# A change to a kernel

A Trainium2 kernel in Tile. Each change is traced through the code before it is run; then its result is given, and at the end why.

## The inputs

From the reference program:

~~~python
kernel_name = 'mk_pixart_seq_d1_seqx_r2_67aa4b'
~~~

The reference program's inputs, by name, type and shape:

~~~text
x: float32 [16, 1024, 512]
ctx_1024: float32 [16, 64, 512]
cond_1024: float32 [16, 512]
L0_xcond_Wq: float32 [512, 512]
L0_xcond_bq: float32 [512]
L0_xcond_Wkv: float32 [512, 1024]
L0_xcond_bkv: float32 [1024]
L0_xcond_Wp: float32 [512, 512]
L0_xcond_bp: float32 [512]
L0_xcond_Wss_q: float32 [512, 1024]
L0_xcond_bss_q: float32 [1024]
L0_xcond_Wss_kv: float32 [512, 1024]
L0_xcond_bss_kv: float32 [1024]
~~~

## The kernel

This version passes the check below. Parts that the changes do not touch are left out, as marked.

~~~python
import math
from contextlib import ExitStack
import concourse.bass as bass
import concourse.tile as tile
from concourse import mybir
from concourse._compat import with_exitstack
from concourse.masks import make_identity
F32 = mybir.dt.float32
AF = mybir.ActivationFunctionType
ALU = mybir.AluOpType
AX = mybir.AxisListType
PSUM = bass.MemoryType.PSUM
P = 128
EPS = 1e-5
@with_exitstack
def cross_attention_block(
    ctx: ExitStack,
    tc: tile.TileContext,
    x: bass.AP,
    context: bass.AP,
    cond: bass.AP,
    w_q: bass.AP,
# ... lines 23 to 28 left out
    b_ss_q: bass.AP,
    w_ss_kv: bass.AP,
    b_ss_kv: bass.AP,
    out: bass.AP,
):
    nc = tc.nc
    B, LQ, H = x.shape
    LKV = context.shape[1]
    NH = 16
    DH = H // NH
    NC = H // P
    HPC = P // DH
    TB = 512
    NT = TB // P
    BPB = LQ // TB
    NB = B * BPB
    NJ = TB // 32
    HK = LKV // 2
    SCALE = 1.0 / math.sqrt(DH)
    assert H == 512 and 2 * LKV == P and BPB == 2 and NC == 4 and HPC == 4 and B == 16
    const = ctx.enter_context(tc.tile_pool(name="const", bufs=1))
    xpool = ctx.enter_context(tc.tile_pool(name="xpool", bufs=2))
    hpool = ctx.enter_context(tc.tile_pool(name="hpool", bufs=1))
    qpool = ctx.enter_context(tc.tile_pool(name="qpool", bufs=2))
    big = ctx.enter_context(tc.tile_pool(name="big", bufs=1))
    rpool = ctx.enter_context(tc.tile_pool(name="rpool", bufs=1))
    opool = ctx.enter_context(tc.tile_pool(name="opool", bufs=1))
    kvpool = ctx.enter_context(tc.tile_pool(name="kvpool", bufs=1))
    wpool = ctx.enter_context(tc.tile_pool(name="wpool", bufs=1))
    dram = ctx.enter_context(tc.tile_pool(name="dram", bufs=2, space=bass.MemoryType.DRAM))
    small = ctx.enter_context(tc.tile_pool(name="small", bufs=3))
    ps_s = ctx.enter_context(tc.tile_pool(name="ps_s", bufs=2, space=PSUM))
    ps_m = ctx.enter_context(tc.tile_pool(name="ps_m", bufs=1, space=PSUM))
# ... lines 62 to 64 left out
    def bank(name, k=None):
        if k is None:
            k = ring.pop(0)
            ring.append(k)
        return ps_m.tile([P, TB], F32, tag=f"mm{k}", name=name)
    early = opool.tile([P, NC, TB], F32, tag="ot", name="early").rearrange("p c n -> p (c n)")
    room = [0]
    def early_tile(p, n):
        room[0] += n
        return early[:p, room[0] - n : room[0]]
# ... lines 75 to 77 left out
    def rows_of(a, i):
        b, s = divmod(i, BPB)
        return a[b, s * TB : (s + 1) * TB, :].rearrange("(t p) h -> p t h", p=P)
    GROUPS = {"A": 0, "B": 1}
    PER = B // len(GROUPS)
    def load_x(i, ts=None):
        t = x_tiles[i] if ts and ts[0] else xpool.tile([P, NT, H], F32, tag="x", name=f"x_{i}")
        if i in GROUPS:
            b = GROUPS[i] * PER
            rows = context[b : b + PER].rearrange("b k h -> (b k) h")
            src = rows.rearrange("(t p) h -> p t h", p=P)
        else:
            src = rows_of(x, i)
        if ts is None:
            nc.sync.dma_start(t, src)
        else:
            for k in ts:
                nc.sync.dma_start(t[:, k, :], src[:, k, :])
        x_tiles[i] = t
    def load_residual(i):
        tag = "r" if i < NB - 1 else "x"
        r = xpool.tile([P, NT, H], F32, tag=tag, name=f"r_{i}")
        nc.sync.dma_start(r, rows_of(x, i))
        r_tiles[i] = r
    w_ss = {}
    SS_HOMES = {
        ("kv", 0): (big, "big0"),
        ("kv", 1): (big, "big1"),
        ("q", 0): (rpool, "spread"),
        ("q", 1): (qpool, "wq"),
    }
    def load_scale_shift(name, w, j, h):
        if h == 0:
            pool, tag = SS_HOMES[name, j]
            w_ss[name, j] = pool.tile([P, NC, H], F32, tag=tag, name=f"wss_{name}_{j}")
        at = h * H + j * (H // 2)
        nc.sync.dma_start(
            w_ss[name, j][:, :, h * (H // 2) : (h + 1) * (H // 2)],
            w[:, at : at + H // 2].rearrange("(c p) o -> p c o", p=P),
        )
    NBR = 6 * NC
    brow = early_tile(NBR, P)
    def load_biases():
        at = 0
        for src, n in ((b_ss_q, 2 * NC), (b_ss_kv, 2 * NC), (b_q, NC), (b_kv[0:H], NC)):
            nc.gpsimd.dma_start(brow[at : at + n, :], src.rearrange("(r f) -> r f", f=P))
            at += n
    w_k_sb = big.tile([P, NC, H], F32, tag="big3", name="w_k_sb")
    wv_sums = xpool.tile([P, 4, NC // 2, H // 2], F32, tag="r", name="wv_sums")
    w_v_sb = xpool.tile([P, NC, H], F32, tag="r", name="w_v_sb")
    def load_context_weights(j, m, k):
        t = (w_k_sb, w_v_sb)[j]
        half = H // 2
        at = j * H + m * half
        nc.sync.dma_start(
            t[:, 2 * k : 2 * k + 2, m * half : (m + 1) * half],
            w_kv[k * half : (k + 1) * half, at : at + half].rearrange("(c p) o -> p c o", p=P),
        )
    w_q_sb = const.tile([P, NC, H], F32, name="w_q_sb")
    def load_query_weights():
        nc.sync.dma_start(w_q_sb, w_q.rearrange("(c p) o -> p c o", p=P))
    b_v_sb = opool.tile([P, H], F32, tag="s1", name="b_v_sb")
    def load_value_bias():
        b = b_kv[H : 2 * H].rearrange("(o h) -> o h", o=1)
        nc.sync.dma_start(b_v_sb, b.to_broadcast([P, H]))
    b_p_sb = const.tile([P, H], F32, name="b_p_sb")
    w_p_sb = const.tile([P, NC, H], F32, name="w_p_sb")
    def load_projection_bias():
        nc.sync.dma_start(b_p_sb, b_p.rearrange("(o h) -> o h", o=1).to_broadcast([P, H]))
    def load_projection():
        nc.sync.dma_start(w_p_sb, w_p.rearrange("(c p) o -> p c o", p=P))
    ident = const.tile([P, P], F32, name="ident")
    make_identity(nc, ident)
    load_biases()
    eps_sb = const.tile([P, 1], F32, name="eps_sb")
    nc.vector.memset(eps_sb, EPS)
    ln_half = const.tile([P, 1], F32, name="ln_half")
    nc.vector.memset(ln_half, -math.log(2.0))
    BW = 32
    WARM = 36
    silu_t = early_tile(P, NC * BW).rearrange("p (c b) -> p c b", c=NC)
    nc.vector.memset(silu_t, 0.0)
    pc = bank("pc", 0)
    for c in range(NC):
        nc.tensor.transpose(
            pc[:, c * B : (c + 1) * B], c_sb[:, c * P : (c + 1) * P], ident[:B, :B]
        )
    pcv = pc[:, : NC * B].rearrange("p (c b) -> p c b", c=NC)
    den = early_tile(P, NC * B).rearrange("p (c b) -> p c b", c=NC)
    nc.scalar.activation(den, pcv, AF.Exp, scale=-1.0)
    nc.vector.tensor_scalar_add(den, den, 1.0)
    nc.vector.reciprocal(den, den)
    nc.vector.tensor_tensor(silu_t[:, :, :B], pcv, den, ALU.mult)
    bias_t = const.tile([P, NBR], F32, name="bias_t")
    bq_t = bias_t[:, 4 * NC : 5 * NC]
    bk_t = bias_t[:, 5 * NC : 6 * NC]
    def biases():
        pb = bank("pb", 1)
        nc.tensor.transpose(pb[:, :NBR], brow, ident[:NBR, :NBR])
        nc.vector.tensor_copy(bias_t, pb[:, :NBR])
        ones = bias_t[:, : 4 * NC].rearrange("p (n h c) -> p n h c", n=2, h=2)[:, :, 0, :]
        nc.vector.tensor_scalar_add(ones, ones, 1.0)
    ss, pss_tiles = {}, {}
    spares = {}
    def spare(name, half):
        if half == 0:
            spares[name] = ps_s.tile([P, 2, TB], F32, tag="s", name=name)
        return spares[name][:, half, :]
    def scale_shift_rows(name, h, e):
        if h == 0 and e == 0:
            pss_tiles[name] = [bank(f"ps{k}_kv", 2 + k) if name == "kv" else spare("ss_q", k) for k in range(2)]
        pss = pss_tiles[name][0]
        for c in range(NC):
            for p in (2 * e, 2 * e + 1):
                nc.tensor.matmul(
                    pss[32 * p : 32 * p + 32, h * P : (h + 1) * P],
                    lhsT=silu_t[:, c, :],
                    rhs=w_ss[name, h][:, c, p * P : (p + 1) * P],
                    start=(c == 0),
                    stop=(c == NC - 1),
                    skip_group_check=True,
                )
    ssr = {}
    def scale_shift_taken(name, h, n=1):
        ssr[name, h] = early_tile(P, n * P)
        nc.vector.tensor_copy(ssr[name, h], pss_tiles[name][0][:, h * P : (h + n) * P])
    def scale_shift(name, off, h, n=1):
        rows = ssr.pop((name, h))
        pst = pss_tiles[name][1]
        if h == 0:
            ss[name] = const.tile([P, 2 * NC, BW], F32, name=f"ss_{name}")
        for k in range(n):
            j = h + k
            nc.tensor.transpose(
                pst[:, j * P : (j + 1) * P], rows[:, k * P : (k + 1) * P], ident
            )
        for j in range(h, h + n):
            both_ = ss[name].rearrange("p (e j c) b -> p e j c b", e=2, j=2)[:, :, j]
            bias = bias_t[:, off : off + 2 * NC].rearrange("p (e j c) -> p e j c", e=2, j=2)
            nc.vector.tensor_tensor(
                both_,
                pst[:, j * P : (j + 1) * P].rearrange("p (e c b) -> p e c b", e=2, c=2),
                bias[:, :, j].unsqueeze(3).to_broadcast([P, 2, 2, BW]),
                ALU.add,
            )
    def row_stats(mv, r):
        bs = small.tile([P, 6], F32, tag="bs", name="bs")
        nc.vector.bn_stats(bs, r)
        nc.vector.bn_aggr(mv, bs)
    def rstd_of(mv, n, apart):
        rstd = small.tile([P, 2, n], F32, tag="rstdq", name="rstdq")
        work = small.tile([P, 4, n], F32, tag="workq", name="workq")
        half, w, ve, minus = (work[:, k, :] for k in range(4))
        mean, var = mv[:, :, 0], mv[:, :, 1]
        nc.scalar.activation(half, var, AF.Ln, bias=eps_sb)
        nc.scalar.activation(half, half, AF.Exp, scale=-0.5, bias=ln_half)
        if apart:
            nc.scalar.activation(w, half, AF.Square, scale=2.0)
            nc.scalar.activation(ve, var, AF.Identity, bias=eps_sb)
            nc.scalar.mul(minus, mean, -1.0)
            nc.gpsimd.tensor_tensor(w, ve, w, ALU.mult)
            nc.gpsimd.tensor_scalar(w, w, -1.0, 3.0, ALU.mult, ALU.add)
            nc.gpsimd.tensor_tensor(rstd[:, 0, :], w, half, ALU.mult)
            nc.gpsimd.tensor_tensor(rstd[:, 1, :], rstd[:, 0, :], minus, ALU.mult)
        else:
            tt = nc.vector.scalar_tensor_tensor
            tt(w, half, -4.0, half, ALU.mult, ALU.mult)
            tt(w, var, EPS, w, ALU.add, ALU.mult)
            tt(rstd[:, 0, :], w, 3.0, half, ALU.add, ALU.mult)
            tt(rstd[:, 1, :], rstd[:, 0, :], -1.0, mean, ALU.mult, ALU.mult)
        return rstd
    q_mv, q_rstd = {}, {}
    def q_stats(i, ts=range(NT)):
        if ts[0] == 0:
            q_mv[i] = small.tile([P, NT, 2], F32, tag="mvq", name=f"mvq_{i}")
        for t in ts:
            row_stats(q_mv[i][:, t, :], x_tiles[i][:, t, :])
    def q_scale(i, h=None):
        if h is None:
            q_rstd[i] = rstd_of(q_mv.pop(i), NT, True)
        else:
            q_rstd[i, h] = rstd_of(q_mv[i][:, 2 * h : 2 * h + 2], 2, False)
    def normalise(dst, src, rstd, j):
        nc.scalar.activation(
            dst, src, AF.Identity, bias=rstd[:, 1, j : j + 1], scale=rstd[:, 0, j : j + 1]
        )
    def hidden(i, ts):
        for t in ts:
            row = x_tiles[i][:, t, :]
            if i != "A":
                normalise(row, row, q_rstd[i], t)
                continue
            rstd, j = q_rstd[i, t // 2], t % 2
            if j == 0:
                nc.vector.tensor_scalar(
                    row, row, rstd[:, 0, j : j + 1], rstd[:, 1, j : j + 1], ALU.mult, ALU.add
                )
            else:
                normalise(row, row, rstd, j)
    def residual(i, ts=range(NT)):
        for t in ts:
            nc.gpsimd.tensor_add(r_tiles[i][:, t, :], r_tiles[i][:, t, :], b_p_sb)
    k_tiles, v_tiles = {}, {}
    xt_tiles, qt_tiles, ht_tiles = {}, {}, {}
    def turn(i, ts):
        if ts[0] == 0:
            ht_tiles[i] = hpool.tile([P, 4, NC, NT, 32], F32, tag="ht", name=f"ht_{i}")
        for t in ts:
            nc.vector.transpose(
                ht_tiles[i][:, :, :, t, :].rearrange("p k c b -> p c k b"),
                x_tiles[i][:, t, :].rearrange("p (c k b) -> p c k b", c=NC, k=4),
            )
        if ts[-1] == NT - 1:
            x_tiles.pop(i)
    def features_tile(i):
        if i in GROUPS:
            pool, tag = (big, "big0") if i == "A" else (qpool, "vb")
            t = pool.tile([P, NC, TB], F32, tag=tag, name=f"xk_{i}", bufs=1)
        else:
            t = qpool.tile([P, 4, NC, NT * 32], F32, tag="xt", name=f"xt_{i}")
        xt_tiles[i] = t
        return t
    def move(i, two=False, ks=range(4)):
        if ks[0] == 0:
            features_tile(i)
        ht, xt = ht_tiles[i], xt_tiles[i]
        if ks[-1] == 3:
            ht_tiles.pop(i)
        for k in ks:
            for g in range(4):
                (nc.gpsimd if two and g % 2 else nc.sync).dma_start(
                    xt[32 * k : 32 * k + 32, g],
                    ht[32 * g : 32 * g + 32, k].rearrange("p c t b -> p c (t b)"),
                )
    def turned_features(i, t):
        if t == 0:
            features_tile(i)
        if t < 2:
            spares[i, t] = ps_s.tile([P, 2, TB], F32, tag="s", name=f"pxk_{i}_{t}")
        turned[i, t] = spares[i, t % 2][:, t // 2, :]
        for c in range(NC):
            nc.tensor.transpose(
                turned[i, t][:, c * P : (c + 1) * P], x_tiles[i][:, t, c * P : (c + 1) * P], ident
            )
        if t == NT - 1:
            x_tiles.pop(i)
    turned = {}
    def modulated(i, k, n, eng):
        t = 2 * n if eng is nc.vector else 2 * n + 1
        for c in (2 * k, 2 * k + 1):
            for j in range(2):
                b = GROUPS[i] * PER + 2 * t + j
                at = c * P + j * LKV
                src = turned[i, t][:, at : at + LKV]
                dst = xt_tiles[i][:, c, t * P + j * LKV : t * P + (j + 1) * LKV]
                scale = ss["kv"][:, c, b : b + 1]
                shift = ss["kv"][:, NC + c, b : b + 1]
                if eng is nc.vector:
                    eng.tensor_scalar(dst, src, scale, shift, ALU.mult, ALU.add)
                else:
                    eng.activation(dst, src, AF.Identity, scale=scale, bias=shift)
    pxt = []
    def turned_products():
        features_tile(0)
        pxt.extend(spare(f"pxt_{c // 2}", c % 2) for c in range(NC))
        for t in range(NT):
            for c in range(NC):
                nc.tensor.transpose(
                    pxt[c][:, t * P : (t + 1) * P], x_tiles[0][:, t, c * P : (c + 1) * P], ident
                )
        x_tiles.pop(0)
    def turned_scaled(c):
        nc.scalar.activation(
            xt_tiles[0][:, :, c].rearrange("p g (t b) -> p t g b", t=NT),
            pxt[c].rearrange("p (t g b) -> p t g b", t=NT, g=4),
            AF.Identity,
            scale=ss["q"][:, c, 0:1],
            bias=ss["q"][:, NC + c, 0:1],
        )
    def scale_features(i, cs=range(NC)):
        xt, b = xt_tiles[i], i // BPB
        for c in cs:
            nc.scalar.activation(
                xt[:, :, c, :],
                xt[:, :, c, :],
                AF.Identity,
                scale=ss["q"][:, c, b : b + 1],
                bias=ss["q"][:, NC + c, b : b + 1],
            )
    HO, HT, HC = H // 2, TB // 2, NC // 2
    wsums, xsums = {}, {}
    def column_half(w, m, k):
        return w[:, k * HC : (k + 1) * HC, m * HO : (m + 1) * HO]
    def column_sums(name, w, tile_, steps=range(4), eng=nc.gpsimd):
        t = wsums[name] = tile_
        for k in steps:
            a, b, op = (
                (column_half(w, 1, 0), column_half(w, 1, 1), ALU.add),
                (t[:, 0], column_half(w, 0, 0), ALU.subtract),
                (column_half(w, 0, 0), column_half(w, 1, 0), ALU.subtract),
                (column_half(w, 0, 1), t[:, 1], ALU.subtract),
            )[k]
            eng.tensor_tensor(t[:, k], a, b, op)
    def feature_half(i, k, n):
        if i in GROUPS:
            return xt_tiles[i][:, k * HC : (k + 1) * HC, n * HT : (n + 1) * HT]
        return xt_tiles[i][:, 2 * n : 2 * n + 2, k * HC : (k + 1) * HC, :]
    def feature_sums(i, eng=nc.gpsimd, steps=range(4)):
        if i in GROUPS:
            if i not in xsums:
                pool, tag = (big, "big1") if i == "A" else (opool, "ot")
                xsums[i] = pool.tile([P, 4, HC, HT], F32, tag=tag, name=f"xk_sums_{i}")
        else:
            if "q" not in xsums:
                xsums["q"] = qpool.tile([P, 4, 2, HC, P], F32, tag="wq", name="xt_sums")
            xsums[i] = xsums["q"]
        t = xsums[i]
        b12 = feature_half(i, 0, 1)
        for k in steps:
            dst, a, b = (
                (t[:, 0], feature_half(i, 1, 1), b12),
                (b12, b12, feature_half(i, 0, 0)),
                (t[:, 1], feature_half(i, 1, 1), b12),
                (t[:, 2], feature_half(i, 1, 0), t[:, 1]),
            )[k]
            eng.tensor_tensor(dst, a, b, ALU.subtract)
    CONTEXT_BANKS = {
        ("A", "k"): (0, 1),
# ... lines 406 to 410 left out
    def operands(i, name, n):
        w, ws, t = {"q": w_q_sb, "k": w_k_sb, "v": w_v_sb}[name], wsums.get(name), xsums.get(i)
        return {
            1: lambda: (column_half(w, 0, 0), feature_half(i, 0, 0)),
            2: lambda: (column_half(w, 0, 1), feature_half(i, 1, 0)),
            3: lambda: (ws[:, 3], feature_half(i, 1, 1)),
            4: lambda: (column_half(w, 1, 1), t[:, 2]),
            5: lambda: (ws[:, 0], feature_half(i, 0, 1)),
            6: lambda: (ws[:, 1], t[:, 1]),
            7: lambda: (ws[:, 2], t[:, 0]),
        }[n]()
    def seven(i, name, n, banks):
# ... lines 423 to 425 left out
        if new:
            qa[name, k] = bank(f"p{name}_{i}_{n}", banks[k])
        acc_ = qa[name, k]
        for m in range(2):
# ... lines 430 to 446 left out
    def seed(i, name, banks):
        qa[name, 1] = bank(f"p{name}_{i}_2", banks[1])
        nc.scalar.copy(qa[name, 1], qa[name, 0])
    OUTS = {1: (0, 0, 0), 2: (1, 0, 0), 6: (0, 1, 0), 7: (1, 1, 1), 3: (0, 0, 1)}
    ADDS = {2: (1, 0, 0), 5: (0, 1, 1), 4: (1, 1, 0)}
    def query_product(i, n):
        seven(i, "q", n, (0, 1))
    def query_seed(i):
        seed(i, "q", (0, 1))
    def places(dst, name, h, k, o):
        pq = qa[name, k][:, o % 2 * HT : (o % 2 + 1) * HT]
        dst = dst[:, o, :].rearrange("p (t g b) -> p g t b", t=NT, g=4)
        return (
            pq.rearrange("p (g t b) -> p g t b", g=2, t=NT),
            dst[:, 2 * h : 2 * h + 2],
        )
    def query_out(i, n):
        k, m, h = OUTS[n]
        if n == 2:
            qt_tiles[i] = qpool.tile([P, NC, TB], F32, tag="qt", name=f"qt_{i}", bufs=1)
        for o in (2 * m, 2 * m + 1):
            src, dst = places(qt_tiles[i], "q", h, k, o)
            nc.scalar.activation(dst, src, AF.Identity, bias=bq_t[:, o : o + 1])
    def query_added(i, n):
        k, m, h = ADDS[n]
        for o in (2, 3):
            src, dst = places(qt_tiles[i], "q", h, k, o)
            nc.vector.tensor_tensor(dst, src, dst, ALU.add)
    K_all = {g: kvpool.tile([P, NC, TB], F32, tag=f"K{g}", name=f"K_{g}") for g in GROUPS}
    V_all = {g: kvpool.tile([P, PER, 2, P], F32, tag=f"V{g}", name=f"V_{g}") for g in GROUPS}
# ... lines 477 to 480 left out
    def key_out(i, n):
        k, m, h = OUTS[n]
        for o in (2 * m, 2 * m + 1):
            src = qa["k", k][:, o % 2 * HT : (o % 2 + 1) * HT]
            dst = K_all[i][:, o, h * HT : (h + 1) * HT]
            nc.scalar.activation(dst, src, AF.Identity, bias=bk_t[:, o : o + 1])
    def key_added(i, n):
        k, m, h = ADDS[n]
        src = qa["k", k].rearrange("p (o n) -> p o n", o=2)
        dst = K_all[i][:, 2 * m : 2 * m + 2, h * HT : (h + 1) * HT]
        nc.vector.tensor_tensor(dst, src, dst, ALU.add)
    stages = {}
    def value_places(i, m, h, k):
        if i not in stages:
            stages[i] = wpool.tile([P, NT, H], F32, tag="WT", name=f"stage_{i}")
        dst = stages[i][:, 2 * h : 2 * h + 2, m * HO : (m + 1) * HO]
        return qa["v", k].rearrange("p (t f) -> p t f", t=2), dst
    def value_out(i, n):
        k, m, h = OUTS[n]
        src, dst = value_places(i, m, h, k)
        b = b_v_sb[:, m * HO : (m + 1) * HO]
        nc.vector.tensor_tensor(dst, src, b.unsqueeze(1).to_broadcast([P, 2, HO]), ALU.add)
    def value_added(i, n):
        k, m, h = ADDS[n]
        src, dst = value_places(i, m, h, k)
        nc.vector.tensor_tensor(dst, src, dst, ALU.add)
    def value_move(i, cs):
        alone = PER - 1 if i == "B" else None
        for c in cs:
            m = c // 2
            cols = slice(c * P, (c + 1) * P)
            for j in range(2):
                ts = list(range(NT))
                if alone is not None and alone % 2 == j:
                    ts.remove(alone // 2)
                nc.sync.dma_start(
                    V_all[i][64 * m : 64 * m + 64, 2 * ts[0] + j : 2 * ts[-1] + j + 1 : 2, c % 2, :],
                    stages[i][j * LKV : (j + 1) * LKV, ts[0] : ts[-1] + 1, cols],
                )
            for z in range(2 if alone is not None else 0):
                at = alone % 2 * LKV + z * HK
                nc.sync.dma_start(
                    V_all[i][32 * c : 32 * c + 32, alone, z, :],
                    stages[i][at : at + HK, alone // 2, cols],
                )
    def context_product(i, name, n):
        seven(i, name, n, CONTEXT_BANKS[i, name])
    def context_out(i, name, n):
        if i != "A" and n == 1:
            seed(i, name, CONTEXT_BANKS[i, name])
        elif n in OUTS and (i, n) != ("A", 2):
            (key_out if name == "k" else value_out)(i, n)
        else:
            (key_added if name == "k" else value_added)(i, n)
    def paired(i):
        return i < NB - 2
    s_tiles, m_tiles = {}, {}
    s_banks = {}
    def score_products(i, z):
        kt, qt = k_tiles[i // BPB], qt_tiles[i]
        pss = [ps_s.tile([P, 2, TB], F32, tag="s", name=f"ps_{i}_{z}_{e}") for e in range(2)]
# ... lines 542 to 551 left out
        if z == 0:
            m_tiles[i] = small.tile([P, 2, HPC, NJ], F32, tag="m2", name=f"m2_{i}")
        if i < NB - 1:
            pool, tag = big, f"big{i % 2 * 2 if z == 0 else 1}"
        else:
            pool, tag = ((hpool, "ht"), (qpool, "xt"))[z]
        s_tiles[i, z] = pool.tile([P, HPC, TB], F32, tag=tag, name=f"s_{i}_{z}")
        s_banks[i, z] = pss
    def maximum(i, z, e):
        nc.vector.tensor_reduce(
            m_tiles[i][:, z, 2 * e : 2 * e + 2, :],
            s_banks[i, z][e].rearrange("p r (j a) -> p r j a", a=32),
            AX.X,
            ALU.max,
            apply_transpose=True,
        )
    def copied(i, z, e):
        nc.scalar.copy(s_tiles[i, z][:, 2 * e : 2 * e + 2, :], s_banks[i, z][e])
    def scores(i, z, crossed=False):
        score_products(i, z)
        maximum(i, z, 0)
        copied(i, z, 1 if crossed else 0)
        maximum(i, z, 1)
        copied(i, z, 0 if crossed else 1)
    def both(dst, src, op):
        nc.vector.tensor_reduce(dst, src.rearrange("p z r j -> p (r j) z"), AX.X, op)
    def spread(i, src, name, other=False):
        if other:
            t = qpool.tile([P, 4, NC, NT * 32], F32, tag="xt", name=name)
            t = t.rearrange("p g c n -> p (g c n)")
        else:
            t = rpool.tile([P, HPC * TB], F32, tag="spread", name=name)
        nc.vector.transpose(t, src.unsqueeze(2).to_broadcast([P, HPC * NJ, 32]))
        return t.rearrange("p (r q) -> p r q", r=HPC)
    mb_tiles = {}
    def maxima(i):
        m = small.tile([P, HPC * NJ], F32, tag="m", name=f"m_{i}")
        both(m, m_tiles.pop(i), ALU.max)
        mb_tiles[i] = spread(i, m, f"mb_{i}", other=i == NB - 1)
    def subtract(i, eng=nc.gpsimd, zs=(0, 1)):
        for z in zs:
            eng.tensor_tensor(s_tiles[i, z], s_tiles[i, z], mb_tiles[i], ALU.subtract)
    l_tiles = {}
    raw_tiles = {}
    def weights(i, z):
        s = p = s_tiles[i, z]
        if z == 1 and paired(i):
            raw_tiles[i] = s
            p = s_tiles[i, z] = big.tile([P, HPC, TB], F32, tag="big3", name=f"p_{i}")
        nc.scalar.activation(p, s, AF.Exp, scale=SCALE)
    def swapped(i):
        for g in range(2):
            at = 64 * g
            nc.sync.dma_start(s_tiles[i, 1][at : at + 32], s_tiles[i, 0][at + 32 : at + 64])
    def again(i, g):
        at = 64 * g
        nc.scalar.activation(
            s_tiles[i, 0][at + 32 : at + 64], raw_tiles[i][at : at + 32], AF.Exp, scale=SCALE
        )
        if g == 1:
            raw_tiles.pop(i)
    def sums(i, z):
        if z == 0:
            l_tiles[i] = small.tile([P, 2, HPC, NJ], F32, tag="l2", name=f"l2_{i}", bufs=1)
        nc.vector.tensor_reduce(
            l_tiles[i][:, z],
            s_tiles[i, z].rearrange("p r (j a) -> p r j a", a=32),
            AX.X,
            ALU.add,
            apply_transpose=True,
        )
    vb_tiles = {}
    def inverse(i):
        v = small.tile([P, HPC * NJ], F32, tag="v", name=f"v_{i}")
        both(v, l_tiles.pop(i), ALU.add)
        nc.vector.reciprocal(v, v)
        vb_tiles[i] = spread(i, v, f"vb_{i}", other=i == NB - 1)
    def divide(i, eng=nc.gpsimd):
        vb = vb_tiles.pop(i)
        for z in range(2):
            eng.tensor_tensor(s_tiles[i, z], s_tiles[i, z], vb, ALU.mult)
    sum_tiles, lt_tiles, vt_rows = {}, {}, {}
    def total(i):
        if 0 < i < NB - 2:
            t = qpool.tile([P, HPC, TB], F32, tag="vb", name=f"sum_{i}", bufs=1)
        else:
            pool, tag = (xpool, "x") if i else (big, "big2")
            t = pool.tile([P, HPC, TB], F32, tag=tag, name=f"sum_{i}")
        nc.gpsimd.tensor_tensor(t, s_tiles[i, 0], s_tiles[i, 1], ALU.add)
        sum_tiles[i] = t
    def row_total(i):
        lt_tiles[i] = small.tile([P, HPC, NJ], F32, tag="lt", name=f"lt_{i}")
        nc.vector.tensor_reduce(
            lt_tiles[i],
            sum_tiles.pop(i).rearrange("p r (j a) -> p r j a", a=32),
            AX.X,
            ALU.add,
            apply_transpose=True,
        )
    def halves_total(i):
        lt_tiles[i] = small.tile([P, HPC, NJ], F32, tag="lt", name=f"lt_{i}")
        both(lt_tiles[i].rearrange("p r j -> p (r j)"), l_tiles.pop(i), ALU.add)
    def inverse_rows(i):
        lt = lt_tiles.pop(i)
        nc.vector.reciprocal(lt, lt)
        v = small.tile([P, NC, NJ], F32, tag="vr", name=f"vr_{i}")
        d = dram.tile([NC, 32, HPC, NJ], F32, tag="lt", name=f"ltd_{i}")
        nc.sync.dma_start(d.rearrange("c a r j -> (c a) r j"), lt)
        for r in range(HPC):
            nc.sync.dma_start(v[32 * r : 32 * r + 32], d[:, :, r, :].rearrange("c a j -> a c j"))
        vt_rows[i] = v
    def spread_rows(i):
        v = vt_rows.pop(i).rearrange("p c j -> p (c j)")
        t = qpool.tile([P, NC, TB], F32, tag="vb", name=f"vb_{i}", bufs=1)
        nc.vector.transpose(
            t.rearrange("p c q -> p (c q)"), v.unsqueeze(2).to_broadcast([P, NC * NJ, 32])
        )
        vb_tiles[i] = t
    def divided(i):
        vb = vb_tiles.pop(i)
        pool, tag = (big, "big2") if i == NB - 2 else (opool, "ot")
        ot = pool.tile([P, NC, TB], F32, tag=tag, name=f"ot_{i}")
        ot_tiles[i] = ot
        po = po_tiles.pop(i)
        for e in range(len(po)):
            if len(po) == NC:
                nc.vector.tensor_tensor(ot[:, e, :], po[e], vb[:, e, :], ALU.mult)
            else:
                cs = slice(2 * e, 2 * e + 2)
                nc.vector.tensor_tensor(ot[:, cs, :], po[e], vb[:, cs, :], ALU.mult)
    po_tiles, ot_tiles = {}, {}
    def mix(i, apart=True, ks=(None,) * NC):
        vt = v_tiles[i // BPB]
        if apart:
            pairs = [ps_s.tile([P, 2, TB], F32, tag="s", name=f"po_{i}_{e}") for e in range(2)]
            po = [pairs[c // 2][:, c % 2, :] for c in range(NC)]
            po_tiles[i] = pairs
        else:
            po = [bank(f"po_{i}_{c}", ks[c]) for c in range(NC)]
            po_tiles[i] = po
        for z in range(2):
            p = s_tiles.pop((i, z))
            if paired(i):
                for r in range(HPC):
                    for g in range(2):
# ... lines 697 to 703 left out
                        )
                continue
            for r in range(HPC):
                for c in range(NC):
# ... lines 708 to 715 left out
    def mixed(i, es=(0, 1)):
        if es[0] == 0:
            if i == NB - 2:
                ot = hpool.tile([P, 4, NC, NT, 32], F32, tag="ht", name=f"ot_{i}")
                ot_tiles[i] = ot.rearrange("p k c t b -> p k (c t b)")
            else:
                ot_tiles[i] = opool.tile([P, NC, TB], F32, tag="ot", name=f"ot_{i}")
        n = NC // len(po_tiles[i])
        for e in es:
            for c in range(2 * e, 2 * e + 2, n):
                dst = ot_tiles[i][:, c : c + n, :] if n > 1 else ot_tiles[i][:, c, :]
                nc.scalar.copy(dst, po_tiles[i][c // n])
    pp_tiles = {}
    def project(i, t, later=False):
        pp = bank(f"pp_{i}_{t}")
        for c in range(NC):
            nc.tensor.matmul(
# ... lines 733 to 741 left out
    def projected(i, t):
        r = r_tiles[i]
        nc.vector.tensor_add(r[:, t, :], pp_tiles.pop((i, t)), r[:, t, :])
        nc.sync.dma_start(rows_of(out, i)[:, t, :], r[:, t, :])
        if t == NT - 1:
            r_tiles.pop(i)
    wt = {}
    def half_weights(k, o):
        return w_p_sb[:, k * HC : (k + 1) * HC, o * HO : (o + 1) * HO]
    def weight_sums():
        tt = nc.gpsimd.tensor_tensor
        WT = wt[0] = wpool.tile([P, 4, HC, HO], F32, tag="WT", name="WT")
        tt(WT[:, 0], half_weights(0, 1), half_weights(1, 1), ALU.add)
        tt(WT[:, 1], WT[:, 0], half_weights(0, 0), ALU.subtract)
        tt(WT[:, 2], half_weights(0, 0), half_weights(0, 1), ALU.subtract)
        tt(WT[:, 3], half_weights(1, 0), WT[:, 1], ALU.subtract)
    b_first, b_second = b_p_sb[:, :HO], b_p_sb[:, HO:]
    b_diff = const.tile([P, HO], F32, name="b_diff")
    acc = {}
    def acc_bank(i, n):
        if n == 2 and i >= NB - 2:
            return 1 if i == NB - 2 else 3
        return (2 if n in (1, 6, 5, 3) else 3) - (2 if i == NB - 1 else 0)
    def biased(i, k):
        b = b_first if k == 2 else b_diff
        k = acc_bank(i, 1 if k == 2 else 7)
        acc[k] = bank(f"pp_{i}_{k}", k)
        b = b.unsqueeze(1).to_broadcast([P, 2, HO])
        nc.scalar.copy(acc[k].rearrange("p (t h) -> p t h", t=2), b)
    s1_tiles, s2_tiles = {}, {}
    def half_rows(i, m, k):
        return ot_tiles[i][:, k * HC : (k + 1) * HC, m * HT : (m + 1) * HT]
    def row_sums(i, n):
        tt = nc.gpsimd.tensor_tensor
        if n == 0:
            s1_tiles[i] = opool.tile([P, HC, HT], F32, tag="s1", name=f"s1_{i}")
            tt(s1_tiles[i], half_rows(i, 1, 0), half_rows(i, 0, 0), ALU.subtract)
            tt(half_rows(i, 1, 0), half_rows(i, 1, 1), half_rows(i, 1, 0), ALU.subtract)
        else:
            s2_tiles[i] = opool.tile([P, HC, HT], F32, tag="s2", name=f"s2_{i}")
            tt(s2_tiles[i], half_rows(i, 1, 1), s1_tiles[i], ALU.subtract)
            tt(half_rows(i, 0, 1), half_rows(i, 0, 1), s2_tiles[i], ALU.subtract)
    def product(i, n):
# ... lines 785 to 795 left out
        if n == 2:
            acc[k] = bank(f"pp_{i}_{n}", k)
        for t in range(2):
            for c in range(HC):
# ... lines 800 to 807 left out
    def added(i, n):
        m, o = {1: (0, 0), 2: (0, 0), 6: (0, 1), 7: (1, 1), 5: (1, 1), 4: (0, 1), 3: (1, 0)}[n]
        r = r_tiles[i][:, 2 * m : 2 * m + 2, o * HO : (o + 1) * HO]
        k = acc_bank(i, n)
        a = acc[k].rearrange("p (t h) -> p t h", t=2)
        if i == NB - 1:
            for ts in ((0,), (1,)) if n == 3 else ((0, 1),):
                ts = slice(ts[0], ts[-1] + 1)
                nc.vector.tensor_add(r[:, ts, :], a[:, ts, :], r[:, ts, :])
                if n in (2, 3, 4, 5):
                    dst = rows_of(out, i)[:, 2 * m : 2 * m + 2, o * HO : (o + 1) * HO]
                    nc.sync.dma_start(dst[:, ts, :], r[:, ts, :])
            return
        nc.vector.tensor_add(r, a, r)
        if n in (3, 4):
            nc.sync.dma_start(
                rows_of(out, i)[:, 2 * m : 2 * m + 2, :], r_tiles[i][:, 2 * m : 2 * m + 2, :]
            )
    w_k_sums = big.tile([P, 4, HC, HO], F32, tag="big2", name="w_k_sums")
    warm = bank("warm", 1)
    for _ in range(WARM):
        nc.tensor.transpose(warm[:, :P], ident, ident)
    load_x("A", (0,))
    load_x("A", (1,))
    load_scale_shift("kv", w_ss_kv, 0, 0)
    load_scale_shift("kv", w_ss_kv, 0, 1)
    load_context_weights(0, 0, 0)
    load_x("A", (2,))
    load_x("A", (3,))
    load_scale_shift("kv", w_ss_kv, 1, 0)
    load_scale_shift("kv", w_ss_kv, 1, 1)
    q_stats("A", (0,))
    q_stats("A", (1,))
    q_stats("A", (2,))
    q_stats("A", (3,))
    biases()
    scale_shift_rows("kv", 0, 0)
    scale_shift_rows("kv", 0, 1)
    q_scale("A", 0)
    q_scale("A", 1)
    hidden("A", (3,))
    hidden("A", (0,))
    hidden("A", (1,))
    turned_features("A", 0)
    load_context_weights(0, 1, 0)
    load_context_weights(0, 1, 1)
    turned_features("A", 1)
    load_context_weights(0, 0, 1)
    scale_shift_taken("kv", 0)
    hidden("A", (2,))
    turned_features("A", 2)
    turned_features("A", 3)
    column_sums("k", w_k_sb, w_k_sums, (0,))
    load_context_weights(1, 0, 0)
    load_context_weights(1, 0, 1)
    scale_shift("kv", 2 * NC, 0)
    load_x(0)
    scale_shift_rows("kv", 1, 0)
    scale_shift_rows("kv", 1, 1)
    column_sums("k", w_k_sb, w_k_sums, (2,))
    modulated("A", 0, 0, nc.scalar)
    modulated("A", 0, 0, nc.vector)
    scale_shift_taken("kv", 1)
    scale_shift("kv", 2 * NC, 1)
    modulated("A", 1, 1, nc.scalar)
    modulated("A", 1, 0, nc.vector)
    context_product("A", "k", 1)
    load_scale_shift("q", w_ss_q, 0, 0)
    load_scale_shift("q", w_ss_q, 0, 1)
    context_product("A", "v", 1)
    column_sums("k", w_k_sb, w_k_sums, (1,))
    modulated("A", 1, 0, nc.scalar)
    context_product("A", "k", 2)
    modulated("A", 0, 1, nc.vector)
    modulated("A", 1, 1, nc.vector)
    modulated("A", 0, 1, nc.scalar)
    context_out("A", "k", 1)
    feature_sums("A", nc.vector, (0,))
    context_product("A", "v", 2)
    feature_sums("A", nc.vector, (1,))
    context_out("A", "k", 2)
    q_stats(0, (0,))
    load_scale_shift("q", w_ss_q, 1, 0)
    load_scale_shift("q", w_ss_q, 1, 1)
    feature_sums("A", nc.vector, (2,))
    load_context_weights(1, 1, 0)
    load_context_weights(1, 1, 1)
    load_value_bias()
    q_stats(0, (1,))
    context_product("A", "k", 7)
    context_out("A", "k", 7)
    load_x("B")
    q_stats(0, (2,))
    q_stats(0, (3,))
    context_product("A", "k", 6)
    q_scale(0)
    scale_shift_rows("q", 0, 0)
    scale_shift_rows("q", 0, 1)
    column_sums("v", w_v_sb, wv_sums, (0,))
    column_sums("v", w_v_sb, wv_sums, (1,))
    hidden(0, (2,))
    hidden(0, (0,))
    scale_shift_rows("q", 1, 0)
    scale_shift_rows("q", 1, 1)
    feature_sums("A", nc.vector, (3,))
    scale_shift_taken("q", 0, 2)
    w_q_sums = qpool.tile([P, 4, HC, HO], F32, tag="wq", name="w_q_sums")
    context_product("A", "k", 4)
    load_query_weights()
    scale_shift("q", 0, 0, 2)
    hidden(0, (3,))
    hidden(0, (1,))
    load_x(1)
    turned_products()
    context_out("A", "v", 1)
    context_out("A", "k", 6)
    context_out("A", "v", 2)
    context_product("A", "k", 5)
    q_stats("B", (0,))
    q_stats("B", (1,))
    turned_scaled(1)
    column_sums("v", w_v_sb, wv_sums, (2,))
    turned_scaled(2)
    turned_scaled(3)
    column_sums("v", w_v_sb, wv_sums, (3,))
    q_stats("B", (2,))
    context_product("A", "v", 6)
    column_sums("k", w_k_sb, w_k_sums, (3,))
    q_stats("B", (3,))
    turned_scaled(0)
    context_product("A", "v", 7)
    context_out("A", "k", 4)
    feature_sums(0, nc.gpsimd, (0,))
    context_out("A", "k", 5)
    context_product("A", "k", 3)
    q_scale("B")
    hidden("B", (0,))
    context_out("A", "v", 7)
    hidden("B", (1,))
    feature_sums(0, nc.gpsimd, (1,))
    context_out("A", "v", 6)
    hidden("B", (3,))
    turned_features("B", 0)
    modulated("B", 0, 0, nc.vector)
    q_stats(1, (0,))
    column_sums("q", w_q_sb, w_q_sums, (2,))
    turned_features("B", 1)
    context_out("A", "k", 3)
    column_sums("q", w_q_sb, w_q_sums, (0,))
    q_stats(1, (1,))
    hidden("B", (2,))
    context_product("A", "v", 5)
    q_stats(1, (2,))
    feature_sums(0, nc.gpsimd, (2,))
    turned_features("B", 2)
    q_stats(1, (3,))
    modulated("B", 0, 0, nc.scalar)
    context_out("A", "v", 5)
    modulated("B", 1, 0, nc.scalar)
    load_projection()
    query_product(0, 1)
    load_projection_bias()
    turned_features("B", 3)
    q_scale(1)
    query_seed(0)
    hidden(1, (0,))
    hidden(1, (1,))
    hidden(1, (2,))
    hidden(1, (3,))
    modulated("B", 1, 1, nc.vector)
    context_product("A", "v", 4)
    column_sums("q", w_q_sb, w_q_sums, (1,))
    context_product("A", "v", 3)
    modulated("B", 0, 1, nc.scalar)
    modulated("B", 0, 1, nc.vector)
    turn(1, (0,))
    turn(1, (1,))
    turn(1, (2,))
    column_sums("q", w_q_sb, w_q_sums, (3,))
    feature_sums(0, nc.gpsimd, (3,))
    query_product(0, 2)
    turn(1, (3,))
    query_out(0, 2)
    context_out("A", "v", 3)
    load_x(2)
    q_stats(2, (0,))
    q_stats(2, (1,))
    move(1, two=True, ks=(0,))
    q_stats(2, (2,))
    modulated("B", 1, 1, nc.scalar)
    move(1, two=True, ks=(1,))
    move(1, two=True, ks=(2,))
    feature_sums("B", nc.gpsimd, (0,))
    query_product(0, 6)
    context_product("B", "k", 1)
    move(1, two=True, ks=(3,))
    query_out(0, 6)
    q_stats(2, (3,))
    q_scale(2)
    query_product(0, 7)
    query_out(0, 7)
    context_out("A", "v", 4)
    context_out("B", "k", 1)
    query_product(0, 5)
    load_x(3)
# ... lines 1013 to 1015 left out
    hidden(2, (1,))
    scale_features(1, (3,))
    query_added(0, 5)
    query_product(0, 3)
    hidden(2, (3,))
    modulated("B", 1, 0, nc.vector)
    turn(2, (0,))
    query_added(0, 4)
    feature_sums("B", nc.gpsimd, (1,))
    query_out(0, 3)
    scale_features(1, (2,))
    feature_sums("B", nc.gpsimd, (2,))
    context_product("B", "k", 6)
    scale_features(1, (0,))
    load_x(4)
    turn(2, (1,))
    turn(2, (2,))
    turn(2, (3,))
    scale_features(1, (1,))
    move(2, ks=(0,))
    move(2, ks=(1,))
# ... lines 1037 to 1044 left out
    q_stats(3, (2,))
    context_out("B", "k", 6)
    query_product(1, 1)
    feature_sums(1, nc.gpsimd, (0,))
    feature_sums(1, nc.gpsimd, (1,))
    feature_sums("B", nc.gpsimd, (3,))
    context_product("B", "k", 2)
    query_seed(1)
    feature_sums(1, nc.gpsimd, (2,))
    context_out("B", "k", 2)
    q_stats(3, (3,))
    q_scale(3)
    score_products(0, 1)
    move(2, ks=(3,))
    query_product(1, 2)
    context_product("B", "k", 7)
    hidden(3, (1,))
    query_product(1, 6)
    context_product("B", "k", 5)
    maximum(0, 1, 0)
    feature_sums(1, nc.gpsimd, (3,))
    maximum(0, 1, 1)
    maxima(0)
# ... lines 1068 to 1082 left out
    turn(3, (1,))
    context_out("B", "k", 7)
    subtract(0, zs=(1,))
    query_out(1, 7)
    value_move("A", (0,))
    query_product(1, 5)
    query_added(1, 5)
    context_product("B", "k", 4)
    context_out("B", "k", 5)
    scale_features(2, (0,))
    scale_features(2, (1,))
    turn(3, (2,))
    weights(0, 0)
    query_product(1, 3)
    context_product("B", "k", 3)
    query_product(1, 4)
    load_x(5)
# ... lines 1100 to 1102 left out
    q_stats(4, (2,))
    context_out("B", "k", 3)
    context_out("B", "k", 4)
    query_added(1, 4)
    move(3, ks=(1,))
    query_out(1, 3)
    scale_features(2, (3,))
    move(3, ks=(2,))
    q_stats(4, (3,))
    context_product("B", "v", 1)
    total(0)
    scale_features(2, (2,))
    score_products(1, 0)
    context_out("B", "v", 1)
    feature_sums(2, nc.gpsimd, (0,))
    query_product(2, 1)
    row_total(0)
    context_product("B", "v", 2)
    swapped(0)
    q_scale(4)
    feature_sums(2, nc.gpsimd, (1,))
    feature_sums(2, nc.gpsimd, (2,))
    maximum(1, 0, 0)
    hidden(4, (0,))
    hidden(4, (1,))
    context_product("B", "v", 6)
    context_out("B", "v", 2)
    maximum(1, 0, 1)
    context_out("B", "v", 6)
    query_seed(2)
    copied(1, 0, 0)
    copied(1, 0, 1)
    move(3, ks=(3,))
    context_product("B", "v", 7)
    context_out("B", "v", 7)
    feature_sums(2, nc.gpsimd, (3,))
    again(0, 0)
    score_products(1, 1)
    scale_features(3, (3,))
    inverse_rows(0)
    context_product("B", "v", 5)
    scale_features(3, (1,))
    maximum(1, 1, 0)
    nc.gpsimd.tensor_tensor(b_diff, b_second, b_first, ALU.subtract)
    maximum(1, 1, 1)
    maxima(1)
    context_product("B", "v", 4)
    context_out("B", "v", 5)
    query_product(2, 6)
    context_out("B", "v", 4)
    load_residual(0)
    value_move("B", (3,))
# ... lines 1155 to 1163 left out
    copied(1, 1, 0)
    context_product("B", "v", 3)
    spread_rows(0)
    context_out("B", "v", 3)
    query_out(2, 2)
    query_out(2, 6)
# ... lines 1170 to 1177 left out
    weights(1, 1)
    scale_features(3, (0,))
    divided(0)
    biased(0, 2)
# ... lines 1182 to 1198 left out
    move(4, ks=(0,))
    scale_features(3, (2,))
    swapped(1)
    move(4, ks=(1,))
# ... lines 1203 to 1210 left out
    weight_sums()
    feature_sums(3, nc.gpsimd, (0,))
    q_stats(5, (3,))
    copied(2, 0, 0)
    score_products(2, 1)
    row_total(1)
    query_seed(3)
    q_scale(5)
    biased(0, 3)
    query_product(3, 2)
# ... lines 1221 to 1224 left out
    query_out(3, 2)
    feature_sums(3, nc.gpsimd, (1,))
    move(4, ks=(3,))
    added(0, 6)
# ... lines 1229 to 1233 left out
    again(1, 1)
    feature_sums(3, nc.gpsimd, (2,))
    inverse_rows(1)
    added(0, 5)
# ... lines 1238 to 1241 left out
    copied(2, 1, 0)
    feature_sums(3, nc.gpsimd, (3,))
    copied(2, 1, 1)
    hidden(5, (1,))
# ... lines 1246 to 1251 left out
    hidden(5, (3,))
    scale_features(4, (3,))
    added(0, 4)
    query_product(3, 6)
# ... lines 1256 to 1269 left out
    query_product(3, 5)
    scale_features(4, (2,))
    product(1, 1)
    total(2)
    query_added(3, 5)
    scale_features(4, (1,))
    query_added(3, 4)
    added(1, 1)
# ... lines 1278 to 1281 left out
    q_stats(6, (2,))
    scale_features(4, (0,))
    q_stats(6, (3,))
    move(5, ks=(0,))
# ... lines 1286 to 1288 left out
    query_out(3, 3)
    feature_sums(4, nc.gpsimd, (0,))
    feature_sums(4, nc.gpsimd, (1,))
    row_total(2)
    inverse_rows(2)
    load_residual(2)
    feature_sums(4, nc.gpsimd, (2,))
    feature_sums(4, nc.gpsimd, (3,))
    move(5, ks=(2,))
# ... lines 1298 to 1492 left out
_INS = [
# ... lines 1494 to 1507 left out
_OUTS = [((16, 1024, 512), "float32")]
def kernel(**inputs):
# ... lines 1510 to 1516 left out
    for name in _INS:
        a = _np.ascontiguousarray(inputs[name])
        arrays[f"in_{name}_dram"] = a
        args.append(nc.dram_tensor(f"in_{name}_dram", a.shape, _mybir.dt.from_np(a.dtype), kind="ExternalInput").ap())
    for i, (shape, dtype) in enumerate(_OUTS):
        dt = _mybir.dt.from_np(_np.dtype(dtype))
        args.append(nc.dram_tensor(f"out_{i}_dram", shape, dt, kind="ExternalOutput").ap())
# ... lines 1524 to 1528 left out
~~~

## The check

Each version is built for the chip and then run in the instruction-level simulator with its race detector on. The run must end, and the outputs must be finite and agree with the reference within bounds. A version can fail by a data race, a semaphore race, a deadlock, NaN or inf, wrong values, a read of memory that it has not written, or a refusal by the build. The simulator fills memory that was never written with NaN and refuses most reads of bytes that still belong to an earlier tile. Tile gives a tile its slot at its first write; tiles of one tag take their slots in the order in which the code first writes them, while other ready work may be reordered; a deadlock over slots is found when the kernel is built. The race detector takes semaphore waits and drains, with what follows from them, as order. Queue order serves between TensorE's matmuls and transposes, except in the row-tile case below; on another engine it does not order a compute instruction's write after an earlier compute instruction's read, whatever the distance. It also counts as data races, when nothing orders them, two engines on one PSUM bank and 32-partition quadrant, reads included; two matmuls from different row tiles of one tiling mode into one bank and quadrant; and two Pool instructions in which different Q7 cores both read or both write the same 16 partitions, the cores being counted from each operand's start partition. A wait on an engine's compute instruction covers its earlier compute instructions. Most reads of SBUF or PSUM bytes last written under another tensor's name are refused, padding included.

## Change 1, to the kernel above

~~~diff
--- before.py
+++ after.py
@@ -185,7 +185,11 @@
         return spares[name][:, half, :]
     def scale_shift_rows(name, h, e):
         if h == 0 and e == 0:
-            pss_tiles[name] = [bank(f"ps{k}_kv", 2 + k) if name == "kv" else spare("ss_q", k) for k in range(2)]
+            if name == "kv":
+                both_rows = bank("ps_kv", 3)
+                pss_tiles[name] = [both_rows[:, k * 2 * P : (k + 1) * 2 * P] for k in range(2)]
+            else:
+                pss_tiles[name] = [spare("ss_q", k) for k in range(2)]
         pss = pss_tiles[name][0]
         for c in range(NC):
             for p in (2 * e, 2 * e + 1):
@@ -261,19 +265,16 @@
         nc.scalar.activation(
             dst, src, AF.Identity, bias=rstd[:, 1, j : j + 1], scale=rstd[:, 0, j : j + 1]
         )
-    def hidden(i, ts):
+    def hidden(i, ts, eng=None):
         for t in ts:
             row = x_tiles[i][:, t, :]
-            if i != "A":
-                normalise(row, row, q_rstd[i], t)
-                continue
-            rstd, j = q_rstd[i, t // 2], t % 2
-            if j == 0:
-                nc.vector.tensor_scalar(
+            rstd, j = (q_rstd[i, t // 2], t % 2) if i == "A" else (q_rstd[i], t)
+            if eng in (None, nc.scalar):
+                normalise(row, row, rstd, j)
+            else:
+                eng.tensor_scalar(
                     row, row, rstd[:, 0, j : j + 1], rstd[:, 1, j : j + 1], ALU.mult, ALU.add
                 )
-            else:
-                normalise(row, row, rstd, j)
     def residual(i, ts=range(NT)):
         for t in ts:
             nc.gpsimd.tensor_add(r_tiles[i][:, t, :], r_tiles[i][:, t, :], b_p_sb)
@@ -354,16 +355,14 @@
             scale=ss["q"][:, c, 0:1],
             bias=ss["q"][:, NC + c, 0:1],
         )
-    def scale_features(i, cs=range(NC)):
+    def scale_features(i, cs=range(NC), eng=None):
         xt, b = xt_tiles[i], i // BPB
         for c in cs:
-            nc.scalar.activation(
-                xt[:, :, c, :],
-                xt[:, :, c, :],
-                AF.Identity,
-                scale=ss["q"][:, c, b : b + 1],
-                bias=ss["q"][:, NC + c, b : b + 1],
-            )
+            t, scale, shift = xt[:, :, c, :], ss["q"][:, c, b : b + 1], ss["q"][:, NC + c, b : b + 1]
+            if eng in (None, nc.scalar):
+                nc.scalar.activation(t, t, AF.Identity, scale=scale, bias=shift)
+            else:
+                eng.tensor_scalar(t, t, scale, shift, ALU.mult, ALU.add)
     HO, HT, HC = H // 2, TB // 2, NC // 2
     wsums, xsums = {}, {}
     def column_half(w, m, k):
@@ -832,66 +831,67 @@
     load_scale_shift("kv", w_ss_kv, 0, 0)
     load_scale_shift("kv", w_ss_kv, 0, 1)
     load_context_weights(0, 0, 0)
+    load_context_weights(1, 0, 0)
+    load_scale_shift("kv", w_ss_kv, 1, 0)
+    load_scale_shift("kv", w_ss_kv, 1, 1)
     load_x("A", (2,))
     load_x("A", (3,))
-    load_scale_shift("kv", w_ss_kv, 1, 0)
-    load_scale_shift("kv", w_ss_kv, 1, 1)
+    load_context_weights(0, 0, 1)
+    load_context_weights(0, 1, 0)
+    load_context_weights(1, 0, 1)
+    load_context_weights(0, 1, 1)
+    load_context_weights(1, 1, 0)
+    load_context_weights(1, 1, 1)
     q_stats("A", (0,))
     q_stats("A", (1,))
+    q_scale("A", 0)
+    scale_shift_rows("kv", 0, 0)
+    biases()
+    hidden("A", (0,), nc.vector)
+    hidden("A", (1,))
+    scale_shift_rows("kv", 0, 1)
+    scale_shift_taken("kv", 0)
+    turned_features("A", 0)
+    scale_shift("kv", 2 * NC, 0)
+    turned_features("A", 1)
+    modulated("A", 0, 0, nc.scalar)
+    modulated("A", 0, 0, nc.vector)
+    context_product("A", "k", 1)
     q_stats("A", (2,))
     q_stats("A", (3,))
-    biases()
-    scale_shift_rows("kv", 0, 0)
-    scale_shift_rows("kv", 0, 1)
-    q_scale("A", 0)
     q_scale("A", 1)
+    scale_shift_rows("kv", 1, 0)
+    scale_shift_rows("kv", 1, 1)
+    scale_shift_taken("kv", 1)
+    context_product("A", "v", 1)
+    scale_shift("kv", 2 * NC, 1)
     hidden("A", (3,))
-    hidden("A", (0,))
-    hidden("A", (1,))
-    turned_features("A", 0)
-    load_context_weights(0, 1, 0)
-    load_context_weights(0, 1, 1)
-    turned_features("A", 1)
-    load_context_weights(0, 0, 1)
-    scale_shift_taken("kv", 0)
-    hidden("A", (2,))
+    modulated("A", 1, 0, nc.vector)
+    modulated("A", 1, 0, nc.scalar)
+    hidden("A", (2,), nc.vector)
     turned_features("A", 2)
     turned_features("A", 3)
+    context_product("A", "k", 2)
+    context_product("A", "v", 2)
+    column_sums("k", w_k_sb, w_k_sums, (2,))
+    modulated("A", 0, 1, nc.scalar)
+    modulated("A", 0, 1, nc.vector)
+    modulated("A", 1, 1, nc.vector)
+    modulated("A", 1, 1, nc.scalar)
+    feature_sums("A", nc.vector, (0,))
+    context_out("A", "k", 1)
+    context_out("A", "v", 1)
+    context_out("A", "k", 2)
     column_sums("k", w_k_sb, w_k_sums, (0,))
-    load_context_weights(1, 0, 0)
-    load_context_weights(1, 0, 1)
-    scale_shift("kv", 2 * NC, 0)
     load_x(0)
-    scale_shift_rows("kv", 1, 0)
-    scale_shift_rows("kv", 1, 1)
-    column_sums("k", w_k_sb, w_k_sums, (2,))
-    modulated("A", 0, 0, nc.scalar)
-    modulated("A", 0, 0, nc.vector)
-    scale_shift_taken("kv", 1)
-    scale_shift("kv", 2 * NC, 1)
-    modulated("A", 1, 1, nc.scalar)
-    modulated("A", 1, 0, nc.vector)
-    context_product("A", "k", 1)
     load_scale_shift("q", w_ss_q, 0, 0)
     load_scale_shift("q", w_ss_q, 0, 1)
-    context_product("A", "v", 1)
     column_sums("k", w_k_sb, w_k_sums, (1,))
-    modulated("A", 1, 0, nc.scalar)
-    context_product("A", "k", 2)
-    modulated("A", 0, 1, nc.vector)
-    modulated("A", 1, 1, nc.vector)
-    modulated("A", 0, 1, nc.scalar)
-    context_out("A", "k", 1)
-    feature_sums("A", nc.vector, (0,))
-    context_product("A", "v", 2)
     feature_sums("A", nc.vector, (1,))
-    context_out("A", "k", 2)
     q_stats(0, (0,))
     load_scale_shift("q", w_ss_q, 1, 0)
     load_scale_shift("q", w_ss_q, 1, 1)
     feature_sums("A", nc.vector, (2,))
-    load_context_weights(1, 1, 0)
-    load_context_weights(1, 1, 1)
     load_value_bias()
     q_stats(0, (1,))
     context_product("A", "k", 7)
@@ -919,7 +919,6 @@
     hidden(0, (1,))
     load_x(1)
     turned_products()
-    context_out("A", "v", 1)
     context_out("A", "k", 6)
     context_out("A", "v", 2)
     context_product("A", "k", 5)
~~~

### Trace

1. Hunks in order.
 - `scale_shift_rows`: for "kv", the two banks `ps0_kv`/`ps1_kv` (tags mm2, mm3) become one bank `ps_kv` on mm3. Rows take columns 0-255, transposes 256-511.
 - `hidden` gains `eng`; without it every row goes to ScalarE.
 - `scale_features` gains `eng`; the printed calls do not pass it.
 - The prologue is reordered: all context weight loads go early, the group A chain runs half by half, and `context_out("A", "v", 1)` moves up, ahead of `load_x(0)`.
 - Its old call after `turned_products()` is removed.

2. Can one bank hold both rows and transposes? Rows for h=0 fill `pss[32p:32p+32, 0:128]` with p=0..3, K=128, so only column tiles are used. Each p is its own quadrant. The first matmul of p clears written-bits in its quadrant only, and c=1..3 then accumulate. Between e=0 and e=1 only `biases()` intervenes, on bank 1. The transposes for h=0 write columns 256-383 once the rows are complete and taken by `scale_shift_taken`. Rows for h=1 start with `start=(c == 0)` at columns 128-255. The Trainium skill says this clears bits and not data, so the transposed columns survive. No group is open when another starts in its quadrant. This closes.

3. Does an engine meet TensorE in bank mm3? `tensor_copy` of the rows, the transposes and the `tensor_tensor` reading `pst` all lie in one tensor, and Tile serialises same-bank pairs of two engines within a tensor. The matmuls and transposes use all 128 rows of the array, so no row tiles differ. Closed.

4. Can the slot order of mm3 stall? `context_product("A", "v", 1)` is now issued before `scale_shift("kv", 2 * NC, 1)`, the last user of `ps_kv`. If the value product's first bank were 3, it would wait on a tile released later. `CONTEXT_BANKS` for ("A", "v") and part of `seven` are left out. Moving kv off mm2 would free bank 2 for it, but that line cannot be read. Left open.

5. Is modulation input ready at its new place? `scale_shift("kv", 2 * NC, 0)` with h=0 fills j=0, which are scale and shift of c=0,1. `modulated("A", 0, 0, ...)` uses k=0, so c=0,1. Vector takes t=2*0=0 and scalar t=1, both turned before. `bias_t` is written by `biases()` earlier. `modulated("A", 1, 0, ...)` uses c=2,3 after `scale_shift` with h=1. For n=1, t=2 and 3 follow `turned_features("A", 2)` and `("A", 3)`. All eight calls are present. Closed.

6. Are the products fed? "k" 1 reads w_k half (0,0) and features c=0,1, columns 0-255: tokens t=0,1, written in step 5. "v" 1 reads w_v (m=0,k=0), loaded by `load_context_weights(1, 0, 0)`. "k" 2 and "v" 2 read features c=2,3, columns 0-255, from `modulated("A", 1, 0, ...)`, and weights from `(0, 0, 1)` and `(1, 0, 1)`. All eight weight quarters are loaded. Closed.

7. Sums and slots. `feature_sums("A", nc.vector, (0,))` reads columns 256-511, written by n=1 modulation. It first writes big1, whose earlier tile `wss_kv_1` was last read by `scale_shift_rows("kv", 1, 1)` before it. `xk_A` on big0 follows the last read of `wss_kv_0`, in rows (0, 1). Column sum step 2 and then 0 write separate parts of `w_k_sums`; step 1 reads `t[:, 0]` after step 0. Closed.

8. Group A statistics. `q_scale("A", 0)` reads `q_mv[:, 0:2]`, written by t=0 and 1; `q_scale("A", 1)` follows t=2 and 3. `hidden("A", (0,), nc.vector)` uses `tensor_scalar` with two [P,1] fp32 pointers of one tile, in SBUF, as the old j==0 branch did. Row 2 also goes to VectorE; rows 1 and 3 to ScalarE. In the i != "A" case, `normalise(row, row, q_rstd[i], t)` keeps its arguments. Legal operands; closed.

9. What does the moved `context_out("A", "v", 1)` read? With i="A" and n=1, the test `i != "A" and n == 1` is false. `n in OUTS` is true and the pair is not ("A", 2), so `value_out("A", 1)` runs. OUTS[1] is (0,0,0), so m=0, h=0 and k=0. It evaluates `b = b_v_sb[:, m * HO : (m + 1) * HO]`, columns 0-255, and adds it to the PSUM product into `stages["A"][:, 0:2, 0:256]`.

10. Who writes `b_v_sb` before that? It is declared by `b_v_sb = opool.tile([P, H], F32, tag="s1", name="b_v_sb")`, which writes nothing. The only printed writer is the DMA in `load_value_bias`. Its call still stands after `feature_sums("A", nc.vector, (2,))`. The new order is: `context_out("A", "v", 1)`, `context_out("A", "k", 2)`, column sum 0, `load_x(0)`, both q loads, column sum 1, feature sum 1, `q_stats(0, (0,))`, two more q loads, feature sum 2, and only then `load_value_bias()`. The removed call came after it.

11. Could scheduling save this? Tile derives dependencies from traced order. The add is traced first, so the later DMA is at most a write after that read and must wait for it; it cannot become the add's source. A tile gets its slot at first write, so at the add `b_v_sb` has neither data nor any write under its name. No earlier tile of tag s1 is printed to supply bytes, and leftover bytes of another name would be refused too. The read is of unwritten memory on every schedule.

12. Are the later value steps fine? `context_out("A", "v", 2)` adds into the same stage after the move, and n=7, 6 and 3 call `value_out` after `load_value_bias()`. Only the moved call is too early.

13. Weighing: the unwritten read of `b_v_sb` in steps 9-11 is certain on printed lines. The slot question of step 4 rests on an unseen constant and ranks below it. NaN would be the consequence if the read were let through, but the read itself comes first. The forecast is a failure by a read of memory never written, at the VectorE add of `value_out("A", 1)`.

Verdict before the run: it reads memory that it has not written, or goes out of bounds (chance of passing: 3 in 100).

### Result

The version read memory that it had not written, or went out of bounds.

~~~text
RuntimeError: Attempt to read data for sbuf tensor b_v_sb_102 (id: 11) accessed memory that's uninitialized
~~~

## Trying a fix

Steps 9 to 11 found this fault: the refused sbuf tensor `b_v_sb_102` (id 11) is the tile `b_v_sb`, read by the moved `context_out("A", "v", 1)` before `load_value_bias()` has been traced. The bias load must precede that add, which can stay where the change put it.

~~~diff
--- before.py
+++ after.py
@@ -843,4 +843,5 @@
     load_context_weights(1, 1, 0)
     load_context_weights(1, 1, 1)
+    load_value_bias()
     q_stats("A", (0,))
     q_stats("A", (1,))
@@ -893,5 +894,4 @@
     load_scale_shift("q", w_ss_q, 1, 1)
     feature_sums("A", nc.vector, (2,))
-    load_value_bias()
     q_stats(0, (1,))
     context_product("A", "k", 7)
~~~

The bias DMA is now traced before every `value_out`, so the add waits for written data. `b_v_sb` remains the first printed tile of tag `s1`, with no added space or slot. The build already passed, which answers the bank-slot doubt of step 4. Remaining risks are a value fault in the shared `ps_kv` bank, should TensorE work be reordered between its groups, or a race the early stop hid. A pass is likelier. Chance of passing: 85 in 100.

The patched version passed the check.

The pass confirms that tracing the bias load ahead of the moved add removes the fault, and that the forecast's two remaining risks did not show in this run; the patched version was not run on a chip. It is a cure: the add keeps its new place and gets a real producer. It gives up only the load's late place, since its DMA now precedes `load_x(0)` and the query scale and shift loads on the sync queue. Directly before `context_out("A", "v", 1)` is another place for it.

## Why change 1 failed

The deciding rule, that never-written memory may as a rule not be read, comes from the check and the message. In the kernel before the change, the first `value_out` came after `load_value_bias()`, and that order alone protected it. On a chip (not run) the code's order would add whatever SBUF held as the value bias to part of group A's values, so the harm is real.

The trace in hindsight. Steps 9 to 11 decided it. Step 2 is false in "only `biases()` intervenes": `hidden("A", (0,), nc.vector)` and `hidden("A", (1,))` also stand between e=0 and e=1; both work in SBUF on VectorE and ScalarE, so its conclusion about the bank holds. Step 4 rested on the left-out `CONTEXT_BANKS` and was left open; the patched version keeps that bank order, and its pass removes the doubt about a build deadlock there.

To carry over. When a reordering moves a consumer earlier in a Tile kernel, list every operand it reads, constants such as a bias tile included, and check that the load or other write that each needs is traced before the new place.
